# A change to a kernel

A Trainium2 kernel in Tile. Each change is traced through the code before it is run; then its result is given, and at the end why.

## The inputs

From the reference program:

~~~python
kernel_name = 'mk_prb_d1_jaxref_r4_0970cb'
_drawn_inputs = setup_inputs
def setup_inputs(seed: int=0):
    np.random.seed(seed)
    _w = jnp.asarray
    def _L0_attn_setup():
        import jax, jax.numpy as jnp
        import numpy as np
        B, L, D = (2, 512, 256)
        H, HD = (16, 64)
        LD = 64
        key = jax.random.key(seed)
        ks = jax.random.split(key, 6)
        s = lambda fan_in: 1.0 / np.sqrt(fan_in)
        x_bld = jax.random.normal(ks[0], (B, L, D), dtype=jnp.float32)
        Wq = jax.random.normal(ks[1], (D, H, HD), dtype=jnp.float32) * s(D)
        Wkv_down = jax.random.normal(ks[2], (D, LD), dtype=jnp.float32) * s(D)
        Wk_up = jax.random.normal(ks[3], (LD, H, HD), dtype=jnp.float32) * s(LD)
        Wv_up = jax.random.normal(ks[4], (LD, H, HD), dtype=jnp.float32) * s(LD)
        Wout = jax.random.normal(ks[5], (H, HD, D), dtype=jnp.float32) * s(H * HD)
        return {'x_bld': x_bld, 'Wq': Wq, 'Wkv_down': Wkv_down, 'Wk_up': Wk_up, 'Wv_up': Wv_up, 'Wout': Wout}
    _L0_attn_in = _L0_attn_setup()
    def _L0_ffn_setup():
        import jax, jax.numpy as jnp
        import numpy as np
        D_MODEL = 256
        key = jax.random.key(seed)
        k_x, k_w, k_a1, k_a2 = jax.random.split(key, 4)
        x = jax.random.normal(k_x, (4, 512, D_MODEL), dtype=jnp.float32)
        weight = jax.random.normal(k_w, (D_MODEL, D_MODEL), dtype=jnp.float32) * 0.02
        aux_weight1 = jax.random.normal(k_a1, (D_MODEL, D_MODEL), dtype=jnp.float32) * 0.02
        aux_weight2 = jax.random.normal(k_a2, (D_MODEL, D_MODEL), dtype=jnp.float32) * 0.02
        bias = jnp.zeros((D_MODEL,), dtype=jnp.float32)
        return {'x': x, 'weight': weight, 'aux_weight1': aux_weight1, 'aux_weight2': aux_weight2, 'bias': bias}
    _L0_ffn_in = _L0_ffn_setup()
    _d = {'L0_attn_x_bld': _L0_attn_in['x_bld'], 'L0_attn_Wq': _L0_attn_in['Wq'], 'L0_attn_Wkv_down': _L0_attn_in['Wkv_down'], 'L0_attn_Wk_up': _L0_attn_in['Wk_up'], 'L0_attn_Wv_up': _L0_attn_in['Wv_up'], 'L0_attn_Wout': _L0_attn_in['Wout'], 'L0_ffn_weight': _L0_ffn_in['weight'], 'L0_ffn_aux_weight1': _L0_ffn_in['aux_weight1'], 'L0_ffn_aux_weight2': _L0_ffn_in['aux_weight2'], 'L0_ffn_bias': _L0_ffn_in['bias']}
    _x0 = _d['L0_attn_x_bld']
    _d['L0_attn_x_bld'] = jax.random.normal(jax.random.fold_in(jax.random.key(seed), 1), (8, 1024, 256), dtype=_x0.dtype)
    del _x0
    return _d
def setup_inputs(seed=0):
    import zlib
    import numpy as np
    out = dict(_drawn_inputs(seed))
    spreads = {'L0_ffn_bias': (0.0, 0.1)}
    factors = {}
    for name, (base, spread) in spreads.items():
        noise = np.random.default_rng([zlib.crc32(name.encode()), seed]).standard_normal(out[name].shape)
        drawn = base * np.exp(spread * noise) if base else spread * noise
        out[name] = jnp.asarray(drawn.astype(out[name].dtype))
    for name, factor in factors.items():
        out[name] = (out[name] * factor).astype(out[name].dtype)
    return out
~~~

## The kernel

This version passes the check below.

~~~python
import math
from contextlib import ExitStack
import concourse.bass as bass
import concourse.tile as tile
from concourse import mybir
from concourse.masks import make_identity
from concourse._compat import with_exitstack
F32 = mybir.dt.float32
FR = mybir.dt.float32r
F16 = mybir.dt.float16
BF = mybir.dt.bfloat16
I32 = mybir.dt.int32
AF = mybir.ActivationFunctionType
ALU = mybir.AluOpType
AX = mybir.AxisListType
PSUM = bass.MemoryType.PSUM
EPS = 1e-5
SHIFT = 4.0 * math.log(2.0)
@with_exitstack
def kernel_body(
    ctx: ExitStack,
    tc: tile.TileContext,
    x: bass.AP,
    wq: bass.AP,
    wdown: bass.AP,
    wkup: bass.AP,
    wvup: bass.AP,
    wout: bass.AP,
    fw: bass.AP,
    fa1: bass.AP,
    fa2: bass.AP,
    fbias: bass.AP,
    out: bass.AP,
):
    nc = tc.nc
    B, L, D = x.shape
    H = wq.shape[1]
    NP = H // 2
    NB = L // 128
    NT = L // 512
    assert D == 256 and wq.shape[2] == 64 and wdown.shape[1] == 64
    const = ctx.enter_context(tc.tile_pool(name="const", bufs=1))
    ident = const.tile([128, 128], F32, name="ident")
    make_identity(nc, ident)
    mask = const.tile([128, 512], BF, name="mask")
    nc.gpsimd.memset(mask, 0.0)
    nc.gpsimd.affine_select(
        out=mask[:, 384:512],
        in_=mask[:, 384:512],
        pattern=[[-1, 128]],
        compare_op=ALU.is_ge,
        fill=-3.0e38,
        base=0,
        channel_multiplier=1,
    )
    junk = const.tile([128, 512], BF, name="junk")
    shift = const.tile([128, 1], F32, name="shift")
    nc.gpsimd.memset(shift, SHIFT)
    GH = const.tile([128, 2, NP, 128], FR, name="GH")
    GL = const.tile([128, 2, NP, 128], FR, name="GL")
    VOH = const.tile([128, NP, 256], FR, name="VOH")
    VOL = const.tile([128, NP, 256], FR, name="VOL")
    WDH = const.tile([128, 2, 128], FR, name="WDH")
    WDL = const.tile([128, 2, 128], FR, name="WDL")
    W3H = const.tile([128, 2, 256], FR, name="W3H")
    W3L = const.tile([128, 2, 256], FR, name="W3L")
    BI = const.tile([2, 256], FR, name="BI")
    ON2 = const.tile([2, 128], FR, name="ON2")
    def dma(dst, src):
        nc.sync.dma_start(dst.bitcast(F32), src.bitcast(F32))
    def split(hi, lo, src):
        nc.scalar.copy(hi, src)
        nc.vector.tensor_tensor(lo, src, hi.bitcast(F32), ALU.subtract)
    with tc.tile_pool(name="wst", bufs=1) as ws, tc.tile_pool(
        name="wrot", bufs=2
    ) as wr, tc.tile_pool(name="wps", bufs=4, space=PSUM) as wp:
        wd = ws.tile([128, 2, 64], F32, name="wd")
        nc.sync.dma_start(wd, wdown.rearrange("(a p) c -> p a c", p=128))
        wqs = ws.tile([128, 2, H * 64], F32, name="wqs")
        nc.sync.dma_start(wqs, wq.rearrange("(a p) h k -> p a (h k)", p=128))
        wks = ws.tile([64, H * 64], F32, name="wks")
        nc.scalar.dma_start(wks, wkup.rearrange("c h k -> c (h k)"))
        wvs = ws.tile([64, H * 64], F32, name="wvs")
        nc.scalar.dma_start(wvs, wvup.rearrange("c h k -> c (h k)"))
        wos = ws.tile([128, NP, 256], F32, name="wos")
        nc.sync.dma_start(wos, wout.rearrange("(p h) k o -> (h k) p o", h=2))
        fws = ws.tile([128, 2, 256], F32, name="fws")
        nc.scalar.dma_start(fws, fw.rearrange("(a p) d -> p a d", p=128))
        a1s = ws.tile([128, 2, 256], F32, name="a1s")
        nc.scalar.dma_start(a1s, fa1.rearrange("(a p) d -> p a d", p=128))
        a2s = ws.tile([128, 2, 256], F32, name="a2s")
        nc.scalar.dma_start(a2s, fa2.rearrange("(a p) d -> p a d", p=128))
        bs = ws.tile([1, 256], F32, name="bs")
        nc.sync.dma_start(bs, fbias.rearrange("(a d) -> a d", a=1))
        pt = wp.tile([64, 256], F32, tag="wp", name="pt")
        for a in range(2):
            nc.tensor.transpose(pt[:, a * 128 : (a + 1) * 128], wd[:, a, :], ident)
        wdt = ws.tile([64, 256], F32, name="wdt")
        nc.scalar.copy(wdt, pt)
        wabs = ws.tile([64, 256], F32, name="wabs")
        nc.scalar.activation(wabs, wdt, AF.Abs)
        mx = ws.tile([64, 1], F32, name="mx")
        nc.vector.tensor_reduce(mx, wabs, AX.X, ALU.max)
        nc.vector.tensor_scalar(mx, mx, 2.0 ** -60, 2.0 ** 60, ALU.max, ALU.min)
        sg = ws.tile([64, 1], F32, name="sg")
        nc.vector.tensor_scalar(
            sg.bitcast(I32), mx.bitcast(I32), 0x7F800000, None, ALU.bitwise_and
        )
        rs = ws.tile([64, 1], F32, name="rs")
        nc.vector.tensor_scalar(
            rs.bitcast(I32), sg.bitcast(I32), -1, 254 << 23, ALU.mult, ALU.add
        )
        sk = ws.tile([64, 1], F32, name="sk")
        nc.vector.tensor_scalar(sk, sg, 0.125, None, ALU.mult)
        wdd = ws.tile([64, 256], F32, name="wdd")
        nc.vector.tensor_scalar(wdd, wdt, rs, None, ALU.mult)
        pd = wp.tile([128, 2, 64], F32, tag="wp", name="pd")
        for a in range(2):
            nc.tensor.transpose(
                pd[:, a, :], wdd[:, a * 128 : (a + 1) * 128], ident[:64, :64]
            )
        for r in range(2):
            split(WDH[:, :, r * 64 : r * 64 + 64], WDL[:, :, r * 64 : r * 64 + 64], pd)
        wksc = ws.tile([64, H * 64], F32, name="wksc")
        nc.vector.tensor_scalar(wksc, wks, sk, None, ALU.mult)
        wvsc = ws.tile([64, H * 64], F32, name="wvsc")
        nc.vector.tensor_scalar(wvsc, wvs, sg, None, ALU.mult)
        bdk = [ws.tile([128, 128], F32, name=f"bdk{i}") for i in range(2)]
        bdv = [ws.tile([128, 128], F32, name=f"bdv{i}") for i in range(2)]
        for t in bdk + bdv:
            nc.gpsimd.memset(t, 0.0)
        for p in range(NP):
            cs = slice(p * 128, (p + 1) * 128)
            pq = wp.tile([128, 256], F32, tag="wp", name="pq")
            for a in range(2):
                nc.tensor.transpose(pq[:, a * 128 : (a + 1) * 128], wqs[:, a, cs], ident)
            wqt = wr.tile([128, 256], F32, name="wqt")
            nc.scalar.copy(wqt, pq)
            pk = wp.tile([128, 128], F32, tag="wp", name="pk")
            nc.tensor.transpose(pk[:, 0:64], wksc[:, cs], ident[:64, :64])
            nc.tensor.transpose(pk[:, 64:128], wvsc[:, cs], ident[:64, :64])
            bk, bv = bdk[p % 2], bdv[p % 2]
            for r in range(2):
                rr = slice(r * 64, r * 64 + 64)
                nc.vector.tensor_copy(bk[rr, rr], pk[rr, 0:64])
                nc.vector.tensor_copy(bv[rr, rr], pk[rr, 64:128])
            pg = wp.tile([128, 2, 128], F32, tag="wp", name="pg")
            for a in range(2):
                nc.tensor.matmul(
                    pg[:, a, :], wqt[:, a * 128 : (a + 1) * 128], bk, start=True, stop=True
                )
            split(GH[:, :, p, :], GL[:, :, p, :], pg)
            pv = wp.tile([128, 256], F32, tag="wp", name="pv")
            nc.tensor.matmul(pv, bv, wos[:, p, :], start=True, stop=True)
            split(VOH[:, p, :], VOL[:, p, :], pv)
        wtt = ws.tile([128, 2, 256], F32, name="wtt")
        t1 = ws.tile([128, 2, 256], F32, name="t1")
        for a in range(2):
            pw = wp.tile([128, 256], F32, tag="wp", name="pw")
            for c in range(2):
                nc.tensor.transpose(
                    pw[:, c * 128 : (c + 1) * 128], fws[:, c, a * 128 : (a + 1) * 128], ident
                )
            nc.scalar.copy(wtt[:, a, :], pw)
        for e in range(2):
            p1 = wp.tile([128, 256], F32, tag="wp", name="p1")
            for a in range(2):
                nc.tensor.matmul(
                    p1,
                    a1s[:, a, e * 128 : (e + 1) * 128],
                    wtt[:, a, :],
                    start=(a == 0),
                    stop=(a == 1),
                )
            nc.scalar.copy(t1[:, e, :], p1)
        for c in range(2):
            p3 = wp.tile([128, 256], F32, tag="wp", name="p3")
            for e in range(2):
                nc.tensor.matmul(
                    p3,
                    t1[:, e, c * 128 : (c + 1) * 128],
                    a2s[:, e, :],
                    start=(e == 0),
                    stop=(e == 1),
                )
            split(W3H[:, c, :], W3L[:, c, :], p3)
        bhl = ws.tile([1, 256], FR, name="bhl")
        blo = ws.tile([1, 256], FR, name="blo")
        split(bhl, blo, bs)
        dma(BI[0:1, :], bhl)
        dma(BI[1:2, :], blo)
        nc.gpsimd.memset(ON2.bitcast(F32), 1.0)
    xp = ctx.enter_context(tc.tile_pool(name="xp", bufs=2))
    hp = ctx.enter_context(tc.tile_pool(name="hp", bufs=2))
    sp = ctx.enter_context(tc.tile_pool(name="sp", bufs=4))
    pp = ctx.enter_context(tc.tile_pool(name="pp", bufs=4))
    ps_s = ctx.enter_context(tc.tile_pool(name="ps_s", bufs=3, space=PSUM))
    ps_m = ctx.enter_context(tc.tile_pool(name="ps_m", bufs=2, space=PSUM))
    ps_a = ctx.enter_context(tc.tile_pool(name="ps_a", bufs=1, space=PSUM))
    ps_x = ctx.enter_context(tc.tile_pool(name="ps_x", bufs=2, space=PSUM))
    xb, xn_s, CK1, CK2, VV, XH, XL = {}, {}, {}, {}, {}, {}, {}
    HT, XT, YT, Y = {}, {}, {}, {}
    def stats(b):
        t = xp.tile([128, NB, 256], F32, tag="x", name="xb")
        xb[b] = t
        for h in range(2):
            nh = NB // 2
            nc.sync.dma_start(
                t[:, h * nh : (h + 1) * nh, :],
                x[b, h * nh * 128 : (h + 1) * nh * 128, :].rearrange(
                    "(n p) d -> p n d", p=128
                ),
            )
        st = sp.tile([128, NB, 6], F32, tag="bst", name="st", bufs=2)
        mv = sp.tile([128, NB, 2], F32, tag="mv", name="mv", bufs=2)
        for i in range(NB):
            nc.vector.bn_stats(st[:, i, :], t[:, i, :])
        for i in range(NB):
            nc.vector.bn_aggr(mv[:, i, :], st[:, i, :])
        v = sp.tile([128, NB], F32, tag="v", name="v", bufs=2)
        r = sp.tile([128, NB], F32, tag="r", name="r", bufs=2)
        w = sp.tile([128, NB], F32, tag="w", name="w", bufs=2)
        nc.vector.tensor_scalar(v, mv[:, :, 1], EPS, None, ALU.add)
        nc.vector.tensor_scalar(
            r.bitcast(I32), v.bitcast(I32), 1, None, ALU.arith_shift_right
        )
        nc.vector.tensor_scalar(
            r.bitcast(I32), r.bitcast(I32), -1, 0x5F3759DF, ALU.mult, ALU.add
        )
        for _ in range(4):
            nc.vector.tensor_tensor(w, r, r, ALU.mult)
            nc.vector.tensor_tensor(w, w, v, ALU.mult)
            nc.vector.tensor_scalar(w, w, -0.5, 1.5, ALU.mult, ALU.add)
            nc.vector.tensor_tensor(r, r, w, ALU.mult)
        xn_s[b] = (mv, r)
    def prep_x(b, T, g):
        if g == 0:
            XH[b, T] = hp.tile([128, 2, 512], FR, tag="xH", name="xH")
            XL[b, T] = hp.tile([128, 2, 512], FR, tag="xL", name="xL")
        xH, xL = XH[b, T], XL[b, T]
        mv, r = xn_s[b]
        ps = ps_x.tile([128, 2, 256], F32, tag="px", name="psx")
        for k in range(2):
            i = T * 4 + g * 2 + k
            xn = sp.tile([128, 256], F32, tag="xn", name="xn", bufs=2)
            nc.vector.tensor_scalar(
                xn, xb[b][:, i, :], mv[:, i, 0:1], r[:, i : i + 1], ALU.subtract, ALU.mult
            )
            for a in range(2):
                nc.tensor.transpose(
                    ps[:, a, k * 128 : (k + 1) * 128], xn[:, a * 128 : (a + 1) * 128], ident
                )
        cs = slice(g * 256, (g + 1) * 256)
        split(xH[:, :, cs], xL[:, :, cs], ps)
    def prep_c(b, T):
        if T == 0:
            CK1[b] = xp.tile([128, L], FR, tag="ck1", name="ck1")
            CK2[b] = xp.tile([65, L], FR, tag="ck2", name="ck2")
            VV[b] = xp.tile([128, NB, 130], F16, tag="vv", name="vv")
            nc.gpsimd.memset(CK2[b][64:65, :].bitcast(F32), 1.0)
            nc.gpsimd.memset(VV[b][:, :, 128:130], 1.0)
        ck1, ck2, vv = CK1[b], CK2[b], VV[b]
        xH, xL = XH[b, T], XL[b, T]
        cs = slice(T * 512, (T + 1) * 512)
        ps = ps_x.tile([128, 512], F32, tag="px", name="psc")
        n = 0
        for w_, x_ in ((WDH, xH), (WDH, xL), (WDL, xH)):
            for a in range(2):
                nc.tensor.matmul(ps, w_[:, a, :], x_[:, a, :], start=(n == 0), stop=(n == 5))
                n += 1
        nc.scalar.copy(ck2[0:64, cs], ps[0:64, :])
        nc.scalar.copy(ck1[64:128, cs], ps[64:128, :])
        nc.vector.tensor_tensor(
            ck1[0:64, cs], ps[0:64, :], ck2[0:64, cs].bitcast(F32), ALU.subtract
        )
        c32 = sp.tile([64, 512], F32, tag="c32", name="c32", bufs=1)
        nc.scalar.copy(c32, ps[0:64, :])
        pv = ps_x.tile([128, 4, 64], F32, tag="px", name="psv")
        for j in range(4):
            nc.tensor.transpose(
                pv[:, j, :], c32[:, j * 128 : (j + 1) * 128], ident[:64, :64]
            )
        js = slice(T * 4, T * 4 + 4)
        nc.scalar.copy(vv[:, js, 64:128], pv)
        nc.vector.tensor_tensor(vv[:, js, 0:64], pv, vv[:, js, 64:128], ALU.subtract)
    def ffn(b, T, ii):
        xH, xL = XH[b, T], XL[b, T]
        cs = slice(ii * 128, (ii + 1) * 128)
        ps = ps_x.tile([128, 256], F32, tag="px", name="psf")
        n = 0
        for x_, w_ in ((xH, W3H), (xL, W3H), (xH, W3L)):
            for a in range(2):
                nc.tensor.matmul(ps, x_[:, a, cs], w_[:, a, :], start=(n == 0), stop=False)
                n += 1
        nc.tensor.matmul(ps, ON2, BI, start=False, stop=True)
        th = sp.tile([128, 256], F32, tag="th", name="th", bufs=2)
        nc.scalar.activation(th, ps, AF.Tanh)
        xs = xb[b][:, T * 4 + ii, :]
        nc.gpsimd.tensor_tensor(xs, xs, th, ALU.add)
    def proj_q(b, T, p):
        xH, xL = XH[b, T], XL[b, T]
        ps = ps_x.tile([128, 512], F32, tag="px", name="psq")
        n = 0
        for w_, x_ in ((GH, xH), (GH, xL), (GL, xH)):
            for a in range(2):
                nc.tensor.matmul(
                    ps, w_[:, a, p, :], x_[:, a, :], start=(n == 0), stop=(n == 5)
                )
                n += 1
        qh = hp.tile([128, 512], FR, tag="qh", name="qh")
        ql = hp.tile([128, 512], FR, tag="ql", name="ql")
        split(qh, ql, ps)
        HT[b, T, p] = qh
        for h in range(2):
            rr = slice(h * 64, h * 64 + 64)
            xt = hp.tile([128, 512], FR, tag=f"xt{h}", name=f"xt{h}")
            yt = hp.tile([65, 512], FR, tag=f"yt{h}", name=f"yt{h}")
            XT[b, T, p, h] = xt
            YT[b, T, p, h] = yt
            dma(xt[0:64, :], qh[rr, :])
            dma(xt[64:128, :], qh[rr, :])
            dma(yt[0:64, :], ql[rr, :])
    def max_pass(b, T, p):
        qh = HT[b, T, p]
        Mx = sp.tile([128, 2, 4], F32, tag="mx", name="Mx", bufs=2)
        cks = (CK2[b], CK1[b])
        for h in range(2):
            rr = slice(h * 64, h * 64 + 64)
            for ii in range(4):
                st = qh[rr, ii * 128 : (ii + 1) * 128]
                init = -3.0e38
                for c in range(T):
                    pm = ps_m.tile([128, 512], F32, tag="pm", name="pm")
                    nc.tensor.matmul(
                        pm, st, cks[h][rr, c * 512 : (c + 1) * 512], start=True, stop=True
                    )
                    m0 = sp.tile([128, 1], F32, tag="m0", name="m0", bufs=8)
                    nc.vector.tensor_reduce(m0, pm, AX.X, ALU.max)
                    init = m0
                n = (ii + 1) * 128
                pm = ps_m.tile([128, 512], F32, tag="pm", name="pm")
                nc.tensor.matmul(
                    pm[:, :n], st, cks[h][rr, T * 512 : T * 512 + n], start=True, stop=True
                )
                nc.vector.tensor_tensor_reduce(
                    out=junk[:, :n],
                    in0=pm[:, :n],
                    in1=mask[:, 512 - n : 512],
                    scale=1.0,
                    scalar=init,
                    op0=ALU.add,
                    op1=ALU.max,
                    accum_out=Mx[:, h, ii : ii + 1],
                )
        pt = ps_x.tile([8, 128], F32, tag="px", name="psm")
        nc.tensor.transpose(pt, Mx.rearrange("p h i -> p (h i)"), ident)
        mt = sp.tile([8, 128], FR, tag="mt", name="mt", bufs=2)
        nc.scalar.activation(mt, pt, AF.Identity, bias=shift[0:8, :], scale=-1.0)
        for h in range(2):
            dma(
                YT[b, T, p, h][64:65, :].rearrange("o (i q) -> o i q", i=4),
                mt[h * 4 : h * 4 + 4, :],
            )
    def banks(T):
        j0 = 4 * T
        A, Bk = [], []
        for h, lst in ((0, A), (1, Bk)):
            for j in range(j0):
                lst.append([(h, j, 0, 512, False)])
            lst.append([(h, j0, 0, 512, True)])
            lst.append([(h, j0 + 1, 128, 384, True), (h, j0 + 3, 384, 128, True)])
        mid = [[(0, j0 + 2, 256, 256, True), (1, j0 + 2, 256, 256, True)]]
        return A, mid, Bk
    def attend(b, T, p):
        ck1, ck2, vv = CK1[b], CK2[b], VV[b]
        A, mid, Bk = banks(T)
        where = {}
        def scores(pieces):
            ps = ps_s.tile([128, 512], F32, tag="ps", name="pss")
            off = 0
            diag = []
            for (h, j, q0, n, dg) in pieces:
                ks = slice(j * 128, (j + 1) * 128)
                nc.tensor.matmul(
                    ps[:, off : off + n],
                    ck1[:, ks],
                    XT[b, T, p, h][:, q0 : q0 + n],
                    start=True,
                    stop=False,
                )
                nc.tensor.matmul(
                    ps[:, off : off + n],
                    ck2[:, ks],
                    YT[b, T, p, h][:, q0 : q0 + n],
                    start=False,
                    stop=True,
                )
                if dg:
                    diag.append(off)
                off += n
            P = pp.tile([128, 512], F32, tag="P", name="P", bufs=4)
            nc.scalar.activation(P, ps, AF.Exp)
            if len(diag) == 1:
                v = P[:, 0:128]
                pat = [[1, 128]]
            elif diag:
                s = diag[1]
                v = P[:, 0 : 128 + s] if s + 128 == 512 else P
                v = bass_pair(P, s)
                pat = [[0, 2], [1, 128]]
            if diag:
                nc.gpsimd.affine_select(
                    out=v,
                    in_=v,
                    pattern=pat,
                    compare_op=ALU.is_ge,
                    fill=0.0,
                    base=0,
                    channel_multiplier=-1,
                )
            hi = pp.tile([128, 512], F16, tag="hi", name="hi", bufs=12)
            lo = pp.tile([128, 512], F16, tag="lo", name="lo", bufs=12)
            nc.scalar.copy(hi, P)
            nc.vector.tensor_tensor(lo, P, hi, ALU.subtract)
            off = 0
            for (h, j, q0, n, dg) in pieces:
                for ii in range(q0 // 128, 4):
                    if off + (ii * 128 - q0) < off + n:
                        o = off + ii * 128 - q0
                        where[h, j, ii] = (hi[:, o : o + 128], lo[:, o : o + 128])
                off += n
        def weighted(h):
            acc = ps_a.tile([128, 4, 66], F32, tag="acc", name="acc")
            for ii in range(4):
                nj = 4 * T + ii + 1
                for j in range(nj):
                    hi, lo = where[h, j, ii]
                    f, l = (j == 0), (j == nj - 1)
                    nc.tensor.matmul(
                        acc[:, ii, 0:65], hi, vv[:, j, 64:129], start=f, stop=False
                    )
                    nc.tensor.matmul(
                        acc[:, ii, 0:64], hi, vv[:, j, 0:64], start=False, stop=False
                    )
                    nc.tensor.matmul(
                        acc[:, ii, 0:65], lo, vv[:, j, 64:129], start=False, stop=l
                    )
            rl = sp.tile([128, 4, 1], F32, tag="rl", name="rl", bufs=4)
            nc.vector.reciprocal(rl, acc[:, :, 64:65])
            hg = 2 * p + h
            for ii in range(4):
                nc.vector.tensor_scalar(
                    Y[b, T][ii][:, hg * 64 : hg * 64 + 64],
                    acc[:, ii, 0:64],
                    rl[:, ii, :],
                    None,
                    ALU.mult,
                )
        if p == 0:
            Y[b, T] = [
                hp.tile([128, H * 64], F32, tag="y", name="y", bufs=6) for _ in range(4)
            ]
        for s in A + mid:
            scores(s)
        weighted(0)
        for s in Bk:
            scores(s)
        weighted(1)
    def bass_pair(P, s):
        if s == 256:
            return P.rearrange("p (a c) -> p a c", a=2)[:, :, 0:128]
        return P.rearrange("p (a c) -> p a c", c=128)[:, 0:4:3, :]
    def out_proj(b, T, ii):
        y = Y[b, T][ii]
        yH = hp.tile([128, NP, 128], FR, tag="yH", name="yH")
        yL = hp.tile([128, NP, 128], FR, tag="yL", name="yL")
        for g in range(0, NP, 4):
            n = min(4, NP - g)
            ps = ps_x.tile([128, 4, 128], F32, tag="px", name="psy")
            for k in range(n):
                nc.tensor.transpose(
                    ps[:, k, :], y[:, (g + k) * 128 : (g + k + 1) * 128], ident
                )
            split(yH[:, g : g + n, :], yL[:, g : g + n, :], ps[:, :n, :])
        po = ps_x.tile([128, 256], F32, tag="px", name="pso")
        n = 0
        for p in range(NP):
            for y_, w_ in ((yH, VOH), (yL, VOH), (yH, VOL)):
                nc.tensor.matmul(
                    po, y_[:, p, :], w_[:, p, :], start=(n == 0), stop=(n == 3 * NP - 1)
                )
                n += 1
        i = T * 4 + ii
        o = sp.tile([128, 256], F32, tag="o", name="o", bufs=2)
        nc.vector.tensor_tensor(o, po, xb[b][:, i, :], ALU.add)
        nc.sync.dma_start(out[b, i * 128 : (i + 1) * 128, :], o)
    units = [(b, T, p) for b in range(B) for T in range(NT) for p in range(NP)]
    halves = [(b, T) for b in range(B) for T in range(NT)]
    def prep_tasks(hidx):
        if hidx >= len(halves):
            return []
        b, T = halves[hidx]
        tk = []
        if T == 0:
            tk.append(lambda: stats(b))
        tk.append(lambda: prep_x(b, T, 0))
        tk.append(lambda: prep_x(b, T, 1))
        tk.append(lambda: prep_c(b, T))
        for ii in range(4):
            tk.append(lambda ii=ii: ffn(b, T, ii))
        return tk
    def post_tasks(hidx):
        b, T = halves[hidx]
        return [lambda ii=ii: out_proj(b, T, ii) for ii in range(4)]
    for t in prep_tasks(0):
        t()
    LQ, LM = 2, 1
    NU = len(units)
    for u in range(min(LQ, NU)):
        proj_q(*units[u])
    for u in range(min(LM, NU)):
        max_pass(*units[u])
    pend = []
    for u in range(NU):
        hidx, p = divmod(u, NP)
        if p == 0:
            pend = (post_tasks(hidx - 1) if hidx else [])
            prep = prep_tasks(hidx + 1)
        if u + LM < NU:
            max_pass(*units[u + LM])
        if u + LQ < NU:
            if p >= NP - LQ:
                while prep:
                    prep.pop(0)()
            proj_q(*units[u + LQ])
        if p == 0:
            for _ in range(2):
                if pend:
                    pend.pop(0)()
        attend(*units[u])
        for _ in range(2):
            if prep:
                prep.pop(0)()
        if pend:
            pend.pop(0)()
        if p == NP - 1:
            while pend:
                pend.pop(0)()
    for t in post_tasks(len(halves) - 1):
        t()
_INS = [
    "L0_attn_x_bld",
    "L0_attn_Wq",
    "L0_attn_Wkv_down",
    "L0_attn_Wk_up",
    "L0_attn_Wv_up",
    "L0_attn_Wout",
    "L0_ffn_weight",
    "L0_ffn_aux_weight1",
    "L0_ffn_aux_weight2",
    "L0_ffn_bias",
]
_OUTS = [((8, 1024, 256), "float32")]
def kernel(**inputs):
    import numpy as _np
    import concourse.bacc as _bacc
    import concourse.tile as _tile
    from concourse import mybir as _mybir
    from concourse.bass_utils import run_bass_kernel_spmd as _run
    nc = _bacc.Bacc("TRN2", target_bir_lowering=False, num_devices=1)
    arrays, args = {}, []
    for name in _INS:
        a = _np.ascontiguousarray(inputs[name])
        arrays[f"in_{name}_dram"] = a
        args.append(
            nc.dram_tensor(
                f"in_{name}_dram", a.shape, _mybir.dt.from_np(a.dtype), kind="ExternalInput"
            ).ap()
        )
    for i, (shape, dtype) in enumerate(_OUTS):
        dt = _mybir.dt.from_np(_np.dtype(dtype))
        args.append(nc.dram_tensor(f"out_{i}_dram", shape, dt, kind="ExternalOutput").ap())
    with _tile.TileContext(nc) as tc:
        kernel_body(tc, *args)
    r = _run(nc, [arrays], core_ids=[0])
    got = tuple(r.results[0][f"out_{i}_dram"] for i in range(len(_OUTS)))
    return got[0]
~~~

## The check

Each version is built for the chip and then run in the instruction-level simulator with its race detector on. The run must end, and the outputs must be finite and agree with the reference within bounds. A version can fail by a data race, a semaphore race, a deadlock, NaN or inf, wrong values, a read of memory that it has not written, or a refusal by the build. The simulator fills memory that was never written with NaN and refuses most reads of bytes that still belong to an earlier tile. Tile gives a tile its slot at its first write; tiles of one tag take their slots in the order in which the code first writes them, while other ready work may be reordered; a deadlock over slots is found when the kernel is built.

## Change 1, to the kernel above

~~~diff
--- before.py
+++ after.py
@@ -15,6 +15,23 @@
 AX = mybir.AxisListType
 PSUM = bass.MemoryType.PSUM
 EPS = 1e-5
+POOL_LO = (2, 6)
+LO_MOD = 9
+XB = 2
+PB = 4
+HB = 7
+YB = 4
+LEAD_Q = 2.5
+LEAD_M = 1.4
+LAG_HI = 0
+LAG_LO = 0
+LAG_PV = 3
+LAG_PV0 = 3
+GROUP = 1
+FIN = 0.12
+POST_BY = 0.6
+PREP_FROM = 0.05
+PREP_BY = 0.65
 SHIFT = 4.0 * math.log(2.0)
 @with_exitstack
 def kernel_body(
@@ -199,7 +216,8 @@
     ps_a = ctx.enter_context(tc.tile_pool(name="ps_a", bufs=1, space=PSUM))
     ps_x = ctx.enter_context(tc.tile_pool(name="ps_x", bufs=2, space=PSUM))
     xb, xn_s, CK1, CK2, VV, XH, XL = {}, {}, {}, {}, {}, {}, {}
-    HT, XT, YT, Y = {}, {}, {}, {}
+    HT, XT, YT, Y, MX = {}, {}, {}, {}, {}
+    cnt = {"lo": 0}
     def stats(b):
         t = xp.tile([128, NB, 256], F32, tag="x", name="xb")
         xb[b] = t
@@ -211,41 +229,57 @@
                     "(n p) d -> p n d", p=128
                 ),
             )
+        for _ in range(4):
+            yield
         st = sp.tile([128, NB, 6], F32, tag="bst", name="st", bufs=2)
         mv = sp.tile([128, NB, 2], F32, tag="mv", name="mv", bufs=2)
         for i in range(NB):
             nc.vector.bn_stats(st[:, i, :], t[:, i, :])
+            yield
         for i in range(NB):
             nc.vector.bn_aggr(mv[:, i, :], st[:, i, :])
+        yield
         v = sp.tile([128, NB], F32, tag="v", name="v", bufs=2)
         r = sp.tile([128, NB], F32, tag="r", name="r", bufs=2)
         w = sp.tile([128, NB], F32, tag="w", name="w", bufs=2)
+        xn_s[b] = (mv, r)
         nc.vector.tensor_scalar(v, mv[:, :, 1], EPS, None, ALU.add)
+        yield
         nc.vector.tensor_scalar(
             r.bitcast(I32), v.bitcast(I32), 1, None, ALU.arith_shift_right
         )
+        yield
         nc.vector.tensor_scalar(
             r.bitcast(I32), r.bitcast(I32), -1, 0x5F3759DF, ALU.mult, ALU.add
         )
-        for _ in range(4):
+        nc.vector.tensor_scalar(v, v, -0.5, None, ALU.mult)
+        yield
+        for _ in range(3):
             nc.vector.tensor_tensor(w, r, r, ALU.mult)
+            yield
             nc.vector.tensor_tensor(w, w, v, ALU.mult)
-            nc.vector.tensor_scalar(w, w, -0.5, 1.5, ALU.mult, ALU.add)
-            nc.vector.tensor_tensor(r, r, w, ALU.mult)
-        xn_s[b] = (mv, r)
-    def prep_x(b, T, g):
+            yield
+            nc.vector.scalar_tensor_tensor(r, w, 1.5, r, ALU.add, ALU.mult)
+            yield
+    NSTAT = 4 + NB + 1 + 3 + 9
+    def normalize(b, T, g):
+        mv, r = xn_s[b]
+        xns = []
+        for k in range(2):
+            i = T * 4 + g * 2 + k
+            xn = sp.tile([128, 256], F32, tag="xn", name="xn", bufs=4)
+            nc.vector.tensor_scalar(
+                xn, xb[b][:, i, :], mv[:, i, 0:1], r[:, i : i + 1], ALU.subtract, ALU.mult
+            )
+            xns.append(xn)
+        return xns
+    def prep_x(b, T, g, xns):
         if g == 0:
             XH[b, T] = hp.tile([128, 2, 512], FR, tag="xH", name="xH")
             XL[b, T] = hp.tile([128, 2, 512], FR, tag="xL", name="xL")
         xH, xL = XH[b, T], XL[b, T]
-        mv, r = xn_s[b]
         ps = ps_x.tile([128, 2, 256], F32, tag="px", name="psx")
-        for k in range(2):
-            i = T * 4 + g * 2 + k
-            xn = sp.tile([128, 256], F32, tag="xn", name="xn", bufs=2)
-            nc.vector.tensor_scalar(
-                xn, xb[b][:, i, :], mv[:, i, 0:1], r[:, i : i + 1], ALU.subtract, ALU.mult
-            )
+        for k, xn in enumerate(xns):
             for a in range(2):
                 nc.tensor.transpose(
                     ps[:, a, k * 128 : (k + 1) * 128], xn[:, a * 128 : (a + 1) * 128], ident
@@ -275,6 +309,7 @@
         )
         c32 = sp.tile([64, 512], F32, tag="c32", name="c32", bufs=1)
         nc.scalar.copy(c32, ps[0:64, :])
+        yield
         pv = ps_x.tile([128, 4, 64], F32, tag="px", name="psv")
         for j in range(4):
             nc.tensor.transpose(
@@ -307,51 +342,53 @@
                     ps, w_[:, a, p, :], x_[:, a, :], start=(n == 0), stop=(n == 5)
                 )
                 n += 1
-        qh = hp.tile([128, 512], FR, tag="qh", name="qh")
-        ql = hp.tile([128, 512], FR, tag="ql", name="ql")
+        qh = hp.tile([128, 512], FR, tag="qh", name="qh", bufs=3)
+        ql = hp.tile([128, 512], FR, tag="ql", name="ql", bufs=3)
         split(qh, ql, ps)
-        HT[b, T, p] = qh
+        HT[b, T, p] = (qh, ql)
+        yield
+    def max_pass(b, T, p):
+        qh, ql = HT[b, T, p]
         for h in range(2):
             rr = slice(h * 64, h * 64 + 64)
-            xt = hp.tile([128, 512], FR, tag=f"xt{h}", name=f"xt{h}")
-            yt = hp.tile([65, 512], FR, tag=f"yt{h}", name=f"yt{h}")
+            xt = hp.tile([128, 512], FR, tag=f"xt{h}", name=f"xt{h}", bufs=XB)
+            yt = hp.tile([65, 512], FR, tag=f"yt{h}", name=f"yt{h}", bufs=XB)
             XT[b, T, p, h] = xt
             YT[b, T, p, h] = yt
             dma(xt[0:64, :], qh[rr, :])
             dma(xt[64:128, :], qh[rr, :])
             dma(yt[0:64, :], ql[rr, :])
-    def max_pass(b, T, p):
-        qh = HT[b, T, p]
-        Mx = sp.tile([128, 2, 4], F32, tag="mx", name="Mx", bufs=2)
+        Mx = sp.tile([128, 2, 4], F32, tag="mx", name="Mx", bufs=3)
         cks = (CK2[b], CK1[b])
-        for h in range(2):
-            rr = slice(h * 64, h * 64 + 64)
-            for ii in range(4):
-                st = qh[rr, ii * 128 : (ii + 1) * 128]
-                init = -3.0e38
-                for c in range(T):
+        m0 = {}
+        for ii in range(4):
+            for c in range(T + 1):
+                for h in range(2):
+                    rr = slice(h * 64, h * 64 + 64)
+                    st = qh[rr, ii * 128 : (ii + 1) * 128]
+                    n = 512 if c < T else (ii + 1) * 128
                     pm = ps_m.tile([128, 512], F32, tag="pm", name="pm")
                     nc.tensor.matmul(
-                        pm, st, cks[h][rr, c * 512 : (c + 1) * 512], start=True, stop=True
+                        pm[:, :n], st, cks[h][rr, c * 512 : c * 512 + n], start=True, stop=True
                     )
-                    m0 = sp.tile([128, 1], F32, tag="m0", name="m0", bufs=8)
-                    nc.vector.tensor_reduce(m0, pm, AX.X, ALU.max)
-                    init = m0
-                n = (ii + 1) * 128
-                pm = ps_m.tile([128, 512], F32, tag="pm", name="pm")
-                nc.tensor.matmul(
-                    pm[:, :n], st, cks[h][rr, T * 512 : T * 512 + n], start=True, stop=True
-                )
-                nc.vector.tensor_tensor_reduce(
-                    out=junk[:, :n],
-                    in0=pm[:, :n],
-                    in1=mask[:, 512 - n : 512],
-                    scale=1.0,
-                    scalar=init,
-                    op0=ALU.add,
-                    op1=ALU.max,
-                    accum_out=Mx[:, h, ii : ii + 1],
-                )
+                    if c < T:
+                        m0[h] = sp.tile([128, 1], F32, tag="m0", name="m0", bufs=8)
+                        nc.vector.tensor_reduce(m0[h], pm, AX.X, ALU.max)
+                    else:
+                        nc.vector.tensor_tensor_reduce(
+                            out=junk[:, :n],
+                            in0=pm[:, :n],
+                            in1=mask[:, 512 - n : 512],
+                            scale=1.0,
+                            scalar=m0[h] if T else -3.0e38,
+                            op0=ALU.add,
+                            op1=ALU.max,
+                            accum_out=Mx[:, h, ii : ii + 1],
+                        )
+                    yield
+        MX[b, T, p] = Mx
+    def max_finish(b, T, p):
+        Mx = MX[b, T, p]
         pt = ps_x.tile([8, 128], F32, tag="px", name="psm")
         nc.tensor.transpose(pt, Mx.rearrange("p h i -> p (h i)"), ident)
         mt = sp.tile([8, 128], FR, tag="mt", name="mt", bufs=2)
@@ -370,72 +407,86 @@
             lst.append([(h, j0, 0, 512, True)])
             lst.append([(h, j0 + 1, 128, 384, True), (h, j0 + 3, 384, 128, True)])
         mid = [[(0, j0 + 2, 256, 256, True), (1, j0 + 2, 256, 256, True)]]
-        return A, mid, Bk
-    def attend(b, T, p):
-        ck1, ck2, vv = CK1[b], CK2[b], VV[b]
-        A, mid, Bk = banks(T)
-        where = {}
-        def scores(pieces):
-            ps = ps_s.tile([128, 512], F32, tag="ps", name="pss")
-            off = 0
-            diag = []
-            for (h, j, q0, n, dg) in pieces:
-                ks = slice(j * 128, (j + 1) * 128)
-                nc.tensor.matmul(
-                    ps[:, off : off + n],
-                    ck1[:, ks],
-                    XT[b, T, p, h][:, q0 : q0 + n],
-                    start=True,
-                    stop=False,
-                )
-                nc.tensor.matmul(
-                    ps[:, off : off + n],
-                    ck2[:, ks],
-                    YT[b, T, p, h][:, q0 : q0 + n],
-                    start=False,
-                    stop=True,
-                )
-                if dg:
-                    diag.append(off)
-                off += n
-            P = pp.tile([128, 512], F32, tag="P", name="P", bufs=4)
-            nc.scalar.activation(P, ps, AF.Exp)
-            if len(diag) == 1:
-                v = P[:, 0:128]
-                pat = [[1, 128]]
-            elif diag:
-                s = diag[1]
-                v = P[:, 0 : 128 + s] if s + 128 == 512 else P
-                v = bass_pair(P, s)
-                pat = [[0, 2], [1, 128]]
-            if diag:
-                nc.gpsimd.affine_select(
-                    out=v,
-                    in_=v,
-                    pattern=pat,
-                    compare_op=ALU.is_ge,
-                    fill=0.0,
-                    base=0,
-                    channel_multiplier=-1,
-                )
-            hi = pp.tile([128, 512], F16, tag="hi", name="hi", bufs=12)
-            lo = pp.tile([128, 512], F16, tag="lo", name="lo", bufs=12)
-            nc.scalar.copy(hi, P)
-            nc.vector.tensor_tensor(lo, P, hi, ALU.subtract)
-            off = 0
-            for (h, j, q0, n, dg) in pieces:
-                for ii in range(q0 // 128, 4):
-                    if off + (ii * 128 - q0) < off + n:
-                        o = off + ii * 128 - q0
-                        where[h, j, ii] = (hi[:, o : o + 128], lo[:, o : o + 128])
-                off += n
-        def weighted(h):
-            acc = ps_a.tile([128, 4, 66], F32, tag="acc", name="acc")
-            for ii in range(4):
-                nj = 4 * T + ii + 1
-                for j in range(nj):
-                    hi, lo = where[h, j, ii]
-                    f, l = (j == 0), (j == nj - 1)
+        return A + mid + Bk
+    def diag_view(P, s):
+        if s == 256:
+            return P.rearrange("p (a c) -> p a c", a=2)[:, :, 0:128]
+        return P.rearrange("p (a c) -> p a c", c=128)[:, 0:4:3, :]
+    class Bank:
+        pass
+    def scores(unit, pieces):
+        b, T, p = unit
+        ck1, ck2 = CK1[b], CK2[b]
+        k = Bank()
+        k.unit, k.pieces = unit, pieces
+        ps = ps_s.tile([128, 512], F32, tag="ps", name="pss")
+        off = 0
+        k.diag = []
+        for (h, j, q0, n, dg) in pieces:
+            ks = slice(j * 128, (j + 1) * 128)
+            nc.tensor.matmul(
+                ps[:, off : off + n],
+                ck1[:, ks],
+                XT[b, T, p, h][:, q0 : q0 + n],
+                start=True,
+                stop=False,
+            )
+            nc.tensor.matmul(
+                ps[:, off : off + n],
+                ck2[:, ks],
+                YT[b, T, p, h][:, q0 : q0 + n],
+                start=False,
+                stop=True,
+            )
+            if dg:
+                k.diag.append(off)
+            off += n
+        P = pp.tile([128, 512], F32, tag="P", name="P", bufs=PB)
+        k.P = P
+        nc.scalar.activation(P, ps, AF.Exp)
+        if k.diag:
+            if len(k.diag) == 1:
+                v, pat = P[:, 0:128], [[1, 128]]
+            else:
+                v, pat = diag_view(P, k.diag[1]), [[0, 2], [1, 128]]
+            nc.gpsimd.affine_select(
+                out=v,
+                in_=v,
+                pattern=pat,
+                compare_op=ALU.is_ge,
+                fill=0.0,
+                base=0,
+                channel_multiplier=-1,
+            )
+        return k
+    def cast_hi(k):
+        k.hi = pp.tile([128, 512], F16, tag="hi", name="hi", bufs=HB)
+        nc.scalar.copy(k.hi, k.P)
+    def cast_lo(k):
+        k.lo = pp.tile([128, 512], F16, tag="lo", name="lo", bufs=HB)
+        cnt["lo"] += 1
+        eng = nc.gpsimd if cnt["lo"] % LO_MOD in POOL_LO else nc.vector
+        eng.tensor_tensor(k.lo, k.P, k.hi, ALU.subtract)
+    accs = {}
+    def weighted(k, head):
+        b, T, p = k.unit
+        vv = VV[b]
+        off = 0
+        for (h, j, q0, n, dg) in k.pieces:
+            if h == head:
+                if (k.unit, h) not in accs:
+                    accs[k.unit, h] = [
+                        ps_a.tile([128, 4, 66], F32, tag="acc", name="acc"),
+                        [0] * 4,
+                        0,
+                    ]
+                rec = accs[k.unit, h]
+                acc = rec[0]
+                for ii in range(q0 // 128, q0 // 128 + n // 128):
+                    o = off + ii * 128 - q0
+                    hi, lo = k.hi[:, o : o + 128], k.lo[:, o : o + 128]
+                    f = sum(rec[1]) == 0
+                    l = sum(rec[1]) == 16 * T + 9
                     nc.tensor.matmul(
                         acc[:, ii, 0:65], hi, vv[:, j, 64:129], start=f, stop=False
                     )
@@ -445,109 +496,160 @@
                     nc.tensor.matmul(
                         acc[:, ii, 0:65], lo, vv[:, j, 64:129], start=False, stop=l
                     )
-            rl = sp.tile([128, 4, 1], F32, tag="rl", name="rl", bufs=4)
-            nc.vector.reciprocal(rl, acc[:, :, 64:65])
-            hg = 2 * p + h
-            for ii in range(4):
-                nc.vector.tensor_scalar(
-                    Y[b, T][ii][:, hg * 64 : hg * 64 + 64],
-                    acc[:, ii, 0:64],
-                    rl[:, ii, :],
-                    None,
-                    ALU.mult,
-                )
-        if p == 0:
-            Y[b, T] = [
-                hp.tile([128, H * 64], F32, tag="y", name="y", bufs=6) for _ in range(4)
-            ]
-        for s in A + mid:
-            scores(s)
-        weighted(0)
-        for s in Bk:
-            scores(s)
-        weighted(1)
-    def bass_pair(P, s):
-        if s == 256:
-            return P.rearrange("p (a c) -> p a c", a=2)[:, :, 0:128]
-        return P.rearrange("p (a c) -> p a c", c=128)[:, 0:4:3, :]
-    def out_proj(b, T, ii):
-        y = Y[b, T][ii]
-        yH = hp.tile([128, NP, 128], FR, tag="yH", name="yH")
-        yL = hp.tile([128, NP, 128], FR, tag="yL", name="yL")
-        for g in range(0, NP, 4):
-            n = min(4, NP - g)
-            ps = ps_x.tile([128, 4, 128], F32, tag="px", name="psy")
-            for k in range(n):
-                nc.tensor.transpose(
-                    ps[:, k, :], y[:, (g + k) * 128 : (g + k + 1) * 128], ident
-                )
-            split(yH[:, g : g + n, :], yL[:, g : g + n, :], ps[:, :n, :])
-        po = ps_x.tile([128, 256], F32, tag="px", name="pso")
-        n = 0
-        for p in range(NP):
-            for y_, w_ in ((yH, VOH), (yL, VOH), (yH, VOL)):
-                nc.tensor.matmul(
-                    po, y_[:, p, :], w_[:, p, :], start=(n == 0), stop=(n == 3 * NP - 1)
-                )
-                n += 1
-        i = T * 4 + ii
-        o = sp.tile([128, 256], F32, tag="o", name="o", bufs=2)
-        nc.vector.tensor_tensor(o, po, xb[b][:, i, :], ALU.add)
-        nc.sync.dma_start(out[b, i * 128 : (i + 1) * 128, :], o)
+                    rec[1][ii] += 1
+                    rec[2] += l
+                if rec[2]:
+                    if (b, T) not in Y:
+                        Y[b, T] = [
+                            hp.tile([128, 2, H, 65], F32, tag="y", name="y", bufs=YB)
+                            for _ in range(2)
+                        ]
+                    for g in range(2):
+                        nc.scalar.copy(
+                            Y[b, T][g][:, :, 2 * p + h, :], acc[:, 2 * g : 2 * g + 2, 0:65]
+                        )
+                    del accs[k.unit, h]
+                    cnt[b, T] = cnt.get((b, T), 0) + 1
+            off += n
+    def rescale(b, T, ii):
+        yu = Y[b, T][ii // 2][:, ii % 2, :, :]
+        rl = sp.tile([128, H, 1], F32, tag="rl", name="rl", bufs=2)
+        nc.vector.reciprocal(rl, yu[:, :, 64:65])
+        y = hp.tile([128, H * 64], F32, tag="yn", name="yn", bufs=1)
+        nc.gpsimd.tensor_tensor(
+            y.rearrange("p (h c) -> p h c", c=64),
+            yu[:, :, 0:64],
+            rl.to_broadcast([128, H, 64]),
+            ALU.mult,
+        )
+        return y
+    def posts(hidx):
+        b, T = halves[hidx]
+        y = rescale(b, T, 0)
+        yield
+        yield
+        for ii in range(4):
+            yH = hp.tile([128, NP, 128], FR, tag="yH", name="yH", bufs=1)
+            yL = hp.tile([128, NP, 128], FR, tag="yL", name="yL", bufs=1)
+            for g in range(0, NP, 4):
+                n = min(4, NP - g)
+                ps = ps_x.tile([128, 4, 128], F32, tag="px", name="psy")
+                for k in range(n):
+                    nc.tensor.transpose(
+                        ps[:, k, :], y[:, (g + k) * 128 : (g + k + 1) * 128], ident
+                    )
+                split(yH[:, g : g + n, :], yL[:, g : g + n, :], ps[:, :n, :])
+                yield
+            if ii < 3:
+                y = rescale(b, T, ii + 1)
+            po = ps_x.tile([128, 256], F32, tag="px", name="pso")
+            n = 0
+            for p in range(NP):
+                for y_, w_ in ((yH, VOH), (yL, VOH), (yH, VOL)):
+                    nc.tensor.matmul(
+                        po, y_[:, p, :], w_[:, p, :], start=(n == 0), stop=(n == 3 * NP - 1)
+                    )
+                    n += 1
+                if p % 2 and p < NP - 1:
+                    yield
+            i = T * 4 + ii
+            o = sp.tile([128, 256], F32, tag="o", name="o", bufs=2)
+            nc.vector.tensor_tensor(o, po, xb[b][:, i, :], ALU.add)
+            nc.sync.dma_start(out[b, i * 128 : (i + 1) * 128, :], o)
+            yield
     units = [(b, T, p) for b in range(B) for T in range(NT) for p in range(NP)]
     halves = [(b, T) for b in range(B) for T in range(NT)]
-    def prep_tasks(hidx):
-        if hidx >= len(halves):
-            return []
+    NU = len(units)
+    def prep(hidx):
         b, T = halves[hidx]
-        tk = []
         if T == 0:
-            tk.append(lambda: stats(b))
-        tk.append(lambda: prep_x(b, T, 0))
-        tk.append(lambda: prep_x(b, T, 1))
-        tk.append(lambda: prep_c(b, T))
+            yield from stats(b)
+        xs = []
+        for g in range(2):
+            xs.append(normalize(b, T, g))
+            yield
+        for g in range(2):
+            prep_x(b, T, g, xs[g])
+            yield
+        yield from prep_c(b, T)
+        yield
         for ii in range(4):
-            tk.append(lambda ii=ii: ffn(b, T, ii))
-        return tk
-    def post_tasks(hidx):
-        b, T = halves[hidx]
-        return [lambda ii=ii: out_proj(b, T, ii) for ii in range(4)]
-    for t in prep_tasks(0):
-        t()
-    LQ, LM = 2, 1
-    NU = len(units)
-    for u in range(min(LQ, NU)):
-        proj_q(*units[u])
-    for u in range(min(LM, NU)):
-        max_pass(*units[u])
-    pend = []
-    for u in range(NU):
-        hidx, p = divmod(u, NP)
-        if p == 0:
-            pend = (post_tasks(hidx - 1) if hidx else [])
-            prep = prep_tasks(hidx + 1)
-        if u + LM < NU:
-            max_pass(*units[u + LM])
-        if u + LQ < NU:
-            if p >= NP - LQ:
-                while prep:
-                    prep.pop(0)()
-            proj_q(*units[u + LQ])
-        if p == 0:
-            for _ in range(2):
-                if pend:
-                    pend.pop(0)()
-        attend(*units[u])
-        for _ in range(2):
-            if prep:
-                prep.pop(0)()
-        if pend:
-            pend.pop(0)()
-        if p == NP - 1:
-            while pend:
-                pend.pop(0)()
-    for t in post_tasks(len(halves) - 1):
-        t()
+            ffn(b, T, ii)
+            yield
+    class Stream:
+        def __init__(self, make, total, npieces, need=None):
+            self.need = need
+            self.make, self.total, self.npieces = make, total, npieces
+            self.u, self.k, self.g = 0, 0, None
+        def pos(self):
+            return self.u + (self.k / self.npieces(self.u) if self.u < self.total else 0)
+        def to(self, target):
+            while self.u < self.total and self.pos() < target - 1e-9:
+                if self.g is None:
+                    if self.need:
+                        self.need(self.u)
+                    self.g = self.make(self.u)
+                try:
+                    next(self.g)
+                    self.k += 1
+                except StopIteration:
+                    self.g = None
+                    self.u += 1
+                    self.k = 0
+    def nmax(u):
+        return 8 if units[u][1] == 0 else 16
+    NPREP = lambda i: 10 + (NSTAT if halves[i][1] == 0 else 0)
+    NPOST = 2 + 4 * ((NP + 3) // 4 + NP // 2)
+    sprep = Stream(prep, len(halves), NPREP)
+    sq = Stream(lambda u: proj_q(*units[u]), NU, lambda u: 1, lambda u: sprep.to(u // NP + 1))
+    sm = Stream(lambda u: max_pass(*units[u]), NU, nmax, lambda u: sq.to(u + 1))
+    spost = Stream(posts, len(halves), lambda i: NPOST)
+    with tc.manual_schedule():
+        sprep.to(1)
+        sq.to(LEAD_Q)
+        sm.to(LEAD_M)
+        fifo_hi, fifo_lo, fifo_pv = [], [], []
+        fin = [0]
+        def finish(n):
+            while fin[0] < min(n, NU):
+                max_finish(*units[fin[0]])
+                fin[0] += 1
+        def advance(n_hi, n_lo, n_pv):
+            while len(fifo_hi) > n_hi:
+                k = fifo_hi.pop(0)
+                cast_hi(k)
+                fifo_lo.append(k)
+            while len(fifo_lo) > n_lo:
+                k = fifo_lo.pop(0)
+                cast_lo(k)
+                for h in sorted({q[0] for q in k.pieces}):
+                    fifo_pv.append((k, h))
+            while len(fifo_pv) > n_pv:
+                weighted(*fifo_pv.pop(0))
+        nb = 0
+        for u in range(NU):
+            hidx, p = divmod(u, NP)
+            bk = banks(units[u][1])
+            sm.to(u + 1)
+            finish(u + 1)
+            for s, pieces in enumerate(bk):
+                k = scores(units[u], pieces)
+                f = (s + 1) / len(bk)
+                sm.to(u + f + LEAD_M)
+                advance(LAG_HI, LAG_LO, 999)
+                fifo_hi.append(k)
+                finish(int(sm.pos() - FIN))
+                sq.to(u + f + LEAD_Q)
+                hf = (p + f) / NP
+                if hidx and cnt.get(halves[hidx - 1], 0) == H:
+                    spost.to(hidx - 1 + min(1.0, hf / POST_BY))
+                if hidx + 1 < len(halves):
+                    sprep.to(hidx + 1 + min(1.0, max(0.0, hf - PREP_FROM) / (PREP_BY - PREP_FROM)))
+                nb += 1
+                if nb % GROUP == 0:
+                    advance(999, 999, LAG_PV0 if units[u][1] == 0 else LAG_PV)
+        advance(0, 0, 0)
+        spost.to(len(halves))
 _INS = [
     "L0_attn_x_bld",
     "L0_attn_Wq",
~~~

### Trace

1. The diff in order.
   - New constants: `XB=2`, `PB=4`, `HB=7`, `YB=4`, leads and lags.
   - `stats`, `prep_c`, `proj_q`, `max_pass` and `posts` become generators, and the rsqrt loop is rewritten with 3 trips.
   - `normalize` is split off, with xn at 4 bufs. qh and ql go to 3 bufs. The xt/yt DMAs move into `max_pass`, and `max_finish` is separate.
   - `scores`, `cast_hi`, `cast_lo` and `weighted` run through FIFOs. acc (ps_a, one bank) gets a single start.
   - Y becomes `[128,2,H,65]`, unnormalised, with `rescale` on GpSimd and DVE. yH and yL drop to 1 buf.
   - The driver becomes `Stream` inside `tc.manual_schedule()`.

2. Rsqrt. v is shifted into r before `v *= -0.5`. Each trip then gives w = r·r, w = w·(−v/2), r = (w+1.5)·r, which is the Newton step. Starting near 3.4e-2, the error goes to 1.7e-3, then 5e-6, then below fp32 rounding. Three trips suffice.

3. Do the yields agree with the piece counts? An excess would let `to` return with work left.
   - `stats`: 4 + 8 + 1 + 3 + 9 = 25 = `NSTAT`.
   - `prep`: 2 + 2 + 1 + 1 + 4 = 10.
   - `posts`: 2 + 4·(2+3+1) = 26, and `NPOST` = 2 + 4·(2+4) = 26.
   - `max_pass`: 8 for T=0 and 16 for T=1.
   
   All agree.

4. `MX[b, T, p] = Mx` stands after the last yield. Can `max_finish` run before it is set? At u=0, `sm.to(1.4)` has already entered unit 1, so unit 0's generator is exhausted. `int(sm.pos() - FIN)` needs a position of n+0.12, which likewise implies exhaustion. For the last unit the target passes NU, so `next` raises StopIteration and sets MX before `finish(NU)`. No missing key.

5. The accumulator. Head 0 has 16T + 4 + 3 + 1 + 2 = 16T+10 pieces, so `l` at sum 16T+9 is the last one. For T=0 the first piece is (0,0,0,512). Its ii=0 hi matmul starts and clears the whole bank's bits. ii=1's first matmul on columns 66..130 finds its bits clear and overwrites, as the Trainium skill's PSUM page states. Head 1 begins in mid with ii=2,3; the same holds.
   
   FIFO order is (mid,0) and then (mid,1), so head 0's copies precede head 1's first write in the single acc slot. The copied columns 0:65 are all written. The offsets `off + ii*128 - q0` match the score layout: j0+3 sits at 384.

6. hi/lo lifetime. Casts happen one bank late, and at most 3 (bank, head) entries stay queued. At most about 5 of the 7 slots are live. P has at most 2 or 3 live of 4.

7. Space in bytes per partition.
   - const 43040.
   - xp 16384+8192+8192+4160 = 36928.
   - hp 16384 (xH, xL) + 12288 (qh, ql) + 16384 (xt, yt) + 33280 (y) + 12288 (yn, yH, yL) = 90624.
   - sp about 12448.
   - pp 8192+14336 = 22528.
   
   The total is about 205568 against about 212,800, so it fits. PSUM is 3+2+1+2 = 8 banks.

8. xt/yt with two slots. At u=0 (T=0, 5 banks), after s=3, f=0.8 gives target 2.2, so unit 2's `dma(xt[0:64...])` is written before unit 0's last scores. Does that deadlock? Head 1's waits on the SP queue for unit 0's s=4 matmuls. PE's path to s=4 runs through max-pass matmuls that read qh and CK, not xt. The SP queue alone stalls. The old code also wrote unit u+2's xt ahead of `attend(u)`. Whether manual order is kept per engine or globally is not in the printed lines.

9. What sits behind the stalled SP entry?
   - The mt DMA of u+1 feeds only unit u+1's scores.
   - The out DMA has o at 2 bufs. Outputs are about 1.1 units apart, so output 3 needs output 1's DMA from two units before. That is free.
   - The x load of the next batch matters, because in-order DVE would stop at `bn_stats` and hold lo and pm. In a T=1 half with 13 banks, hf > 0.05 first holds at p=0, s=5 (f=6/13, hf=0.0577), which issues the load. Unit u+2's xt comes at f=8/13, s=7. The load is ahead of it, and behind unit u+1's DMAs, whose wait is on unit u−1's finished scores.
   
   No cycle follows.

10. qh with 3 slots: proj_q(u+3) appears at f>0.5 of unit u and takes qh[u]'s slot. That slot's readers were max_pass(u) and DMAs already needed by scores u. mt with 2 slots: mt[u+1] needs mt[u−1]'s DMA, already done.

11. `po` is held across yields in ps_x, which has 2 slots, while psq, psm and psx tiles pass. If slots rotated strictly, the second passer would wait on po, whose remaining matmuls are later on PE. Slots come from a free pool, so passers reuse the other slot; each is evacuated by instructions traced right after it. No second long-held px tile exists: psc's readers all precede its yield.

12. yn, yH and yL with one buf. `rescale(ii+1)` is traced after all ii transposes, and the next yH split after all po matmuls. Y uses 2 tiles per half with 4 slots. Half hidx−1 is consumed by hf=0.6, before half hidx+1's first copy. The `cnt == H` guard, with all 16 heads copied, precedes the first `rescale`.

13. xb[b+1] reuses b−1's slot, whose last out reads were in half (b,0). XH, CK and VV likewise have their last readers a half earlier. `sq` reaches the next half at hf about 0.69, after `PREP_BY` 0.65, and `need` forces prep anyway. Rows changed by `ffn` for T=0 are not those normalised for T=1.

14. Operands. GpSimd's tensor_tensor on P/hi/lo and on yu/rl are all SBUF. acc is read by ScalarE. `scalar_tensor_tensor` has its in-place r aligned elementwise. `rl.to_broadcast([128, H, 64])` expands a size-1 last dim. All are legal on the printed rules. Max-pass values: m0[h] from c=0 seeds the c=1 reduce of the same ii and h, which is correct.

15. Weighing. The riskiest access is unit u+2's xt/yt write into unit u's slots with scores outstanding. It is closed by the engine-wise wait and by the x load preceding it at s=5. Second is po held across yields, closed by free-pool slots. What remains is how manual ordering treats such a slot wait, where a deadlock would be the failure. The forecast is a pass.

Verdict before the run: it passes the check (chance of passing: 74 in 100).

### Result

The version passed the check.

## Why change 1 passed

A near version deadlocked:

~~~text
DeadlockException: Deadlock detected!
Tile psm_2304 (needed by I-2305, InstMatmult from kernel.py::372) is waiting for a slot of tag 'px' of pool 'ps_x' (bufs=2); all of that tag's slots are held by pso_2292, psq_2289.
If the tiles on a line above must be live at the same time, raise bufs= for their tag or give some of them another tag.
  line 644, in kernel: with _tile.TileContext(nc) as tc:
~~~

From that version to this one (the hunks that bear on the fault; 10 others are left out):

~~~diff
--- before.py
+++ after.py
@@ -291,4 +310,5 @@
         c32 = sp.tile([64, 512], F32, tag="c32", name="c32", bufs=1)
         nc.scalar.copy(c32, ps[0:64, :])
+        yield
         pv = ps_x.tile([128, 4, 64], F32, tag="px", name="psv")
         for j in range(4):
@@ -323,6 +343,4 @@
                 )
                 n += 1
-            if n < 6:
-                yield
         qh = hp.tile([128, 512], FR, tag="qh", name="qh", bufs=3)
         ql = hp.tile([128, 512], FR, tag="ql", name="ql", bufs=3)
@@ -369,4 +387,7 @@
                         )
                     yield
+        MX[b, T, p] = Mx
+    def max_finish(b, T, p):
+        Mx = MX[b, T, p]
         pt = ps_x.tile([8, 128], F32, tag="px", name="psm")
         nc.tensor.transpose(pt, Mx.rearrange("p h i -> p (h i)"), ident)
@@ -378,5 +399,4 @@
                 mt[h * 4 : h * 4 + 4, :],
             )
-        yield
     def banks(T):
         j0 = 4 * T
@@ -501,31 +523,39 @@
             ALU.mult,
         )
-        yield
-        yH = hp.tile([128, NP, 128], FR, tag="yH", name="yH", bufs=1)
-        yL = hp.tile([128, NP, 128], FR, tag="yL", name="yL", bufs=1)
-        for g in range(0, NP, 4):
-            n = min(4, NP - g)
-            ps = ps_x.tile([128, 4, 128], F32, tag="px", name="psy")
-            for k in range(n):
-                nc.tensor.transpose(
-                    ps[:, k, :], y[:, (g + k) * 128 : (g + k + 1) * 128], ident
-                )
-            split(yH[:, g : g + n, :], yL[:, g : g + n, :], ps[:, :n, :])
-            yield
-        po = ps_x.tile([128, 256], F32, tag="px", name="pso")
-        n = 0
-        for p in range(NP):
-            for y_, w_ in ((yH, VOH), (yL, VOH), (yH, VOL)):
-                nc.tensor.matmul(
-                    po, y_[:, p, :], w_[:, p, :], start=(n == 0), stop=(n == 3 * NP - 1)
-                )
-                n += 1
-            if p % 2 and p < NP - 1:
+        return y
+    def posts(hidx):
+        b, T = halves[hidx]
+        y = rescale(b, T, 0)
+        yield
+        yield
+        for ii in range(4):
+            yH = hp.tile([128, NP, 128], FR, tag="yH", name="yH", bufs=1)
+            yL = hp.tile([128, NP, 128], FR, tag="yL", name="yL", bufs=1)
+            for g in range(0, NP, 4):
+                n = min(4, NP - g)
+                ps = ps_x.tile([128, 4, 128], F32, tag="px", name="psy")
+                for k in range(n):
+                    nc.tensor.transpose(
+                        ps[:, k, :], y[:, (g + k) * 128 : (g + k + 1) * 128], ident
+                    )
+                split(yH[:, g : g + n, :], yL[:, g : g + n, :], ps[:, :n, :])
                 yield
-        i = T * 4 + ii
-        o = sp.tile([128, 256], F32, tag="o", name="o", bufs=2)
-        nc.vector.tensor_tensor(o, po, xb[b][:, i, :], ALU.add)
-        nc.sync.dma_start(out[b, i * 128 : (i + 1) * 128, :], o)
-        yield
+            if ii < 3:
+                y = rescale(b, T, ii + 1)
+            po = ps_x.tile([128, 256], F32, tag="px", name="pso")
+            n = 0
+            for p in range(NP):
+                for y_, w_ in ((yH, VOH), (yL, VOH), (yH, VOL)):
+                    nc.tensor.matmul(
+                        po, y_[:, p, :], w_[:, p, :], start=(n == 0), stop=(n == 3 * NP - 1)
+                    )
+                    n += 1
+                if p % 2 and p < NP - 1:
+                    yield
+            i = T * 4 + ii
+            o = sp.tile([128, 256], F32, tag="o", name="o", bufs=2)
+            nc.vector.tensor_tensor(o, po, xb[b][:, i, :], ALU.add)
+            nc.sync.dma_start(out[b, i * 128 : (i + 1) * 128, :], o)
+            yield
     units = [(b, T, p) for b in range(B) for T in range(NT) for p in range(NP)]
     halves = [(b, T) for b in range(B) for T in range(NT)]
@@ -568,9 +598,9 @@
                     self.k = 0
     def nmax(u):
-        return 9 if units[u][1] == 0 else 17
-    NPREP = lambda i: 8 - (halves[i][1] != 0)
-    NPOST = 4 * (2 + (NP + 3) // 4 + (NP - 1) // 2)
+        return 8 if units[u][1] == 0 else 16
+    NPREP = lambda i: 10 + (NSTAT if halves[i][1] == 0 else 0)
+    NPOST = 2 + 4 * ((NP + 3) // 4 + NP // 2)
     sprep = Stream(prep, len(halves), NPREP)
-    sq = Stream(lambda u: proj_q(*units[u]), NU, lambda u: 3, lambda u: sprep.to(u // NP + 1))
+    sq = Stream(lambda u: proj_q(*units[u]), NU, lambda u: 1, lambda u: sprep.to(u // NP + 1))
     sm = Stream(lambda u: max_pass(*units[u]), NU, nmax, lambda u: sq.to(u + 1))
     spost = Stream(posts, len(halves), lambda i: NPOST)
@@ -592,20 +627,26 @@
             while len(fifo_pv) > n_pv:
                 weighted(*fifo_pv.pop(0))
+        nb = 0
         for u in range(NU):
             hidx, p = divmod(u, NP)
             bk = banks(units[u][1])
             sm.to(u + 1)
+            finish(u + 1)
             for s, pieces in enumerate(bk):
                 k = scores(units[u], pieces)
                 f = (s + 1) / len(bk)
                 sm.to(u + f + LEAD_M)
-                advance(LAG_HI, LAG_LO, LAG_PV)
+                advance(LAG_HI, LAG_LO, 999)
                 fifo_hi.append(k)
+                finish(int(sm.pos() - FIN))
                 sq.to(u + f + LEAD_Q)
                 hf = (p + f) / NP
-                if hidx:
+                if hidx and cnt.get(halves[hidx - 1], 0) == H:
                     spost.to(hidx - 1 + min(1.0, hf / POST_BY))
                 if hidx + 1 < len(halves):
                     sprep.to(hidx + 1 + min(1.0, max(0.0, hf - PREP_FROM) / (PREP_BY - PREP_FROM)))
+                nb += 1
+                if nb % GROUP == 0:
+                    advance(999, 999, LAG_PV0 if units[u][1] == 0 else LAG_PV)
         advance(0, 0, 0)
         spost.to(len(halves))
~~~

The weak place is tag `px`: `ps_x` has `bufs=2` for eight differently named tiles. `posts` keeps `pso` open over three yields (`if p % 2 and p < NP - 1`), so one slot can stay taken while other streams run. Everything else that takes a `px` slot must then finish inside one resumption.

In the near version `proj_q` broke that. `if n < 6: yield` left `psq` partly accumulated, with its `split` not yet written. The max stream then asked for `psm`, and the message names exactly this: `psm_2304` waits while both slots are held by `pso_2292` and `psq_2289`. Under `tc.manual_schedule()` the matmuls that would end either tile come after the `psm` transpose in the written order on TensorE. That order is likely what closes the cycle; the message gives only the slots.

Here `proj_q` writes its six matmuls and both halves of `split` before its only yield, and `sq` counts one piece. `prep_c` yields only after the last reader of `psc` and before `psv` is created. `prep_x`, `ffn`, `max_finish` and each `psy` group also contain no yield between first write and last read. So `pso` is the only tile held across yields, and the other slot is always given back by work already written. The deciding rule comes from the code and the message.

The trace in hindsight. The forecast was right. Step 11 decided it: "No second long-held px tile exists". It covered `psc`, though for `psq` and `psm` it relied on the general phrase "evacuated by instructions traced right after it", which the code bears out.

Its "free pool" claim rested on builder behaviour; the pass and the message, which lists the slot holders, agree with it. Step 8 left open whether the early xt/yt write for unit u+2 could deadlock; the pass settles that for this build, and step 9 gave the queue order. Recounted and equal: 25, 10 and 26 yields, 16T+10 pieces, 5 and 13 banks, 205568 bytes. Behaviour on a chip was not run.

To carry over. When tasks become generators interleaved in a manual schedule, list every tile of a shared tag that is still open at a yield. At least one slot must remain for the tiles that other streams create and release within one resumption.
